# A change to a kernel

A Trainium2 kernel in raw Bass. Each change is traced through the code before it is run; then its result is given, and at the end why.

## The inputs

From the reference program:

~~~python
kernel_name = 'mk_prb_d1_jaxref_r8_3d8673'
~~~

The reference program's inputs, by name, type and shape:

~~~text
L0_attn_x: float32 [2, 1024, 256]
L0_attn_qkv_w: float32 [16, 48]
L0_attn_conv_w0: float32 [8, 1, 3, 3]
L0_attn_conv_b0: float32 [8]
L0_attn_conv_w1: float32 [8, 1, 3, 3]
L0_attn_conv_b1: float32 [8]
L0_attn_proj_w: float32 [16, 16]
L0_attn_proj_b: float32 [16]
L0_attn_ln_w: float32 [16]
L0_attn_ln_b: float32 [16]
L0_ffn_gate_weight: float32 [16, 256]
L0_ffn_e_score_correction_bias: float32 [16]
L0_ffn_gate_proj: float32 [16, 176, 256]
L0_ffn_up_proj: float32 [16, 176, 256]
L0_ffn_down_proj: float32 [16, 256, 176]
L0_ffn_shared_gate_w: float32 [352, 256]
L0_ffn_shared_up_w: float32 [352, 256]
L0_ffn_shared_down_w: float32 [256, 352]
~~~

## The kernel

This version passes the check below. Parts that the changes do not touch are left out, as marked.

~~~python
from contextlib import ExitStack
import concourse.bass as bass
from concourse import mybir
F32 = mybir.dt.float32
F32R = mybir.dt.float32r
ALU = mybir.AluOpType
ACT = mybir.ActivationFunctionType
AX = mybir.AxisListType
P = 128
B = 2
ROWS = 1024
H = 256
KT = H // P
T = B * ROWS
C = 16
TOK = H // C
WIN = 8
HD = C // 2
NE = 16
TOP = 6
I = 176
SI = 2 * I
NBLK = 4
BT = T // NBLK
TILES = BT // P
SHARED = -(-SI // P)
# ... lines 27 to 29 left out
WTILE = UP + H
SLOTS = 8
RAW = 3
LN_EPS = 1e-5
GROUPS = [(0, 3), (3, 6), (9, 6), (15, 6), (21, 4)]
COMBO = 3 * HD * P
C_QKV, C_PROJ, C_GATE = 0, 3 * C, 4 * C
C_ROW = C_GATE + KT * NE
R_BIAS, R_LNW, R_LNB, R_PB, R_CW, R_CB = 0, NE, NE + C, NE + 2 * C, NE + 3 * C, NE + 3 * C + 6 * HD
CONSTS = C_ROW + R_CB + 2 * HD
def first_unit(g):
    return sum(n for _, n in GROUPS[:g]) * NBLK
# ... lines 42 to 50 left out
class Tally:
    def __init__(self):
        self.n, self.it, self.per = 0, None, 0
    def add(self, k=1):
# ... lines 55 to 59 left out
        self.it, self.per, self.start = it, per, self.n
# ... lines 61 to 63 left out
        self.it = None
def new_splits(g, block, i):
    at = {NBLK - 2: {2: 0, 5: 1}, NBLK - 1: {2: 2, 3: 3, 4: 4, 5: 5}}.get(block, {})
    return [at[i]] if g < 4 and i in at and at[i] < GROUPS[g + 1][1] else []
def raw_loads(g, block, i):
    at = {NBLK - 2: {0: 0, 1: 1, 2: 2}, NBLK - 1: {0: 3, 1: 4, 3: 5}}.get(block, {})
    return [at[i]] if g < 4 and i in at and at[i] < GROUPS[g + 1][1] else []
def pieces(g, block, i):
    if (g, block, i) == (4, NBLK - 1, GROUPS[4][1] - 1):
        return (slice(0, BT // 2), slice(BT // 2, BT))
    return (slice(0, BT),)
def segments(tile):
    row = (tile - SHARED) * P
    e = row // I
    cut = min(P, (e + 1) * I - row)
# ... lines 79 to 81 left out
def build(nc, x, wall, consts, out):
    ctx = ExitStack()
    with ctx:
        def sb(name, shape, dt=F32):
            return ctx.enter_context(nc.sbuf_tensor(name, shape, dt))
        def sem(name):
            return ctx.enter_context(nc.semaphore(name))
        comb_dram = nc.dram_tensor("comb_dram", [NE, T], F32).ap()
        xn_dram = nc.dram_tensor("xn_dram", [P, TOK * H], F32).ap()
        xpix = sb("xpix", [P, TOK * H])
        yacc = sb("yacc", [P, TOK * H])
        xT_hi = sb("xT_hi", [P, KT, T], F32R)
        xT_lo = sb("xT_lo", [P, KT, T], F32R)
        qkv = sb("qkv", [P, 2 * B * COMBO])
        w_hi = sb("w_hi", [P, SLOTS, WTILE], F32R)
        w_lo = sb("w_lo", [P, SLOTS, WTILE], F32R)
        raw = sb("raw", [P, RAW, WTILE])
        comb = sb("comb", [P, 2, BT])
        sil = sb("sil", [P, 2, BT])
        inter = sb("inter", [P, 2, BT])
        in_hi = sb("in_hi", [P, 2, BT], F32R)
        in_lo = sb("in_lo", [P, 2, BT], F32R)
        prod = sb("prod", [P, 2, HD * P])
        cst = sb("cst", [P, CONSTS])
        ident = sb("ident", [P, P])
        mask8 = sb("mask8", [P, WIN])
# ... lines 108 to 116 stand in the diff
        mv = sb("mv", [P, TOK, 2])
        rstd = sb("rstd", [P, TOK])
        expo = sb("expo", [P, 4])
        mx = sb("mx", [P, 2, P])
        guA = [ctx.enter_context(nc.psum_tensor(f"gate{i}", [P, BT], F32)) for i in range(2)]
# ... lines 122 to 128 stand in the diff
        comb_in = [sem(f"comb_in{i}") for i in range(2)]
        masks, gen, stat, rstd_ok, shift_ok, xn_act, xn_dve = sem("masks"), sem("gen"), sem("stat"), sem("rstd_ok"), sem("shift_ok"), sem("xn_act"), sem("xn_dve")
        proj_ok, gw_ok, blk_ok, tp, hi_ok, lo_ok = sem("proj_ok"), sem("gw_ok"), sem("blk_ok"), sem("tp"), sem("hi_ok"), sem("lo_ok")
# ... lines 132 to 138 stand in the diff
        step, sub_ok, exp_ok, att_ok, attx_ok = sem("step"), sem("sub_ok"), sem("exp_ok"), sem("att_ok"), sem("attx_ok")
        at_ps, at_sb, z_ps, z_sb, sq_ok = sem("at_ps"), sem("at_sb"), sem("z_ps"), sem("z_sb"), sem("sq_ok")
        var_ok, dev_ok, rest_ok = sem("var_ok"), sem("dev_ok"), sem("rest_ok")
        row = cst[:, C_ROW:CONSTS]
        xw = xpix[:, :].rearrange("p (m w) -> p m w", m=TOK)
        attT = qkv[:, 0:4096].rearrange("p (m h r) -> p m h r", h=2, m=16)
# ... lines 145 to 185 stand in the diff
            for g in range(1, 5):
                m0, n = GROUPS[g]
                r0 = first_unit(g) - first_unit(1)
                def comb_block(b, blk, slots_new):
                    for i in range(n):
                        if not (slots_new and i < 2):
                            sp.wait_ge(t_ok, r0 + n * b + i - 1)
                        for p0, p1, e in segments(m0 + i):
                            sp.dma_start(comb[p0:p1, i % 2, :],
                                         comb_dram[e:e + 1, bass.ds(b * BT, BT)].to_broadcast([p1 - p0, BT])
                                         ).then_inc(comb_in[i % 2], 16)
                        for k in raw_loads(g, blk, i):
                            load_raw(m0 + n + k)
                comb_block(0, 0, g == 1)
                with sp.Fori(1, NBLK - 2) as b:
# ... lines 201 to 219 stand in the diff
                                    pattern=[[-1, P]], channel_multiplier=1).then_inc(masks, 1)
            nc.gpsimd.affine_select(out=mask8[:, :], in_=mask8[:, :], compare_op=ALU.is_ge, fill=0.0, base=0,
                                    pattern=[[-C, WIN]], channel_multiplier=1).then_inc(gen, 1)
            pool.wait_ge(gen, 4)
            nc.gpsimd.affine_select(out=mask8[:, :], in_=mask8[:, :], compare_op=ALU.is_ge, fill=0.0, base=C - 1,
                                    pattern=[[C, WIN]], channel_multiplier=-1).then_inc(masks, 1)
            for q in range(4):
                pool.wait_ge(stat, q + 1)
                nc.gpsimd.tensor_tensor(rstd[:, 4 * q:4 * q + 4], mv[:, 4 * q:4 * q + 4, 1], expo[:, 0:4], ALU.pow
                                        ).then_inc(rstd_ok, 1)
                pool.wait_ge(rstd_ok, q + 1)
                nc.gpsimd.tensor_tensor(mv[:, 4 * q:4 * q + 4, 0], mv[:, 4 * q:4 * q + 4, 0], rstd[:, 4 * q:4 * q + 4], ALU.mult
# ... lines 232 to 238 stand in the diff
                pool.wait_ge(ihi_ok, u + 1 + w)
# ... lines 240 to 245 stand in the diff
                    lo(u - 1, (u - 1) % 2)
                for m in early_splits(u):
                    split_lo(m)
            for g in range(1, 5):
                m0, n = GROUPS[g]
                U0 = first_unit(g)
                def unit_block(b, blk):
                    for i in range(n):
                        u = U0 + n * b + i
                        pool.wait_ge(comb_in[i % 2], (U0 - first_unit(1)) * 16 + n * 16 * b + 32 * (i // 2 + 1))
                        for w, cols in enumerate(pieces(g, blk, i)):
                            pool.wait_ge(sil_ok, u + 1 + w)
                            nc.gpsimd.tensor_tensor(sil[:, i % 2, cols], sil[:, i % 2, cols], comb[:, i % 2, cols], ALU.mult
# ... lines 259 to 267 left out
            for w, cols in enumerate(pieces(4, NBLK - 1, GROUPS[4][1] - 1)):
                lo(first_unit(5) - 1, 1, w, cols)
        @block.scalar
        def _(act):
            def split_hi(m):
                act.wait_ge(raw_in[m % RAW], 16 * (m // RAW + 1))
                if m >= SLOTS:
                    act.wait_ge(d_ok, last_unit(m - SLOTS) + 1)
# ... lines 276 to 298 stand in the diff
                bt, i, jh = n // 16, n // 2 % WIN, n % 2
                act.wait_ge(qkv_ps, n + 1)
                src = misc[n % 2][:, 0:3 * C * WIN].rearrange("p (t r d j) -> p r t d j", t=3, r=2, j=WIN)
                for br in range(2):
                    c0 = (bt * 2 + br) * COMBO
                    dst = qkv[:, c0:c0 + COMBO].rearrange("p (t d k) -> p t d k", t=3, d=HD)
                    if br == 0:
                        dst = dst[:, :, :, i * 16 + jh * 8:i * 16 + jh * 8 + 8]
                    else:
                        dst = dst.rearrange("p t d (j i) -> p i t d j", i=WIN)[:, i, :, :, jh * 8:jh * 8 + 8]
                    last = nc.scalar.activation(dst, src[:, br], ACT.Copy)
                last.then_inc(qkv_ok, 1)
            def silu(u, par, early, parts=(slice(0, BT),)):
# ... lines 312 to 316 left out
            def hi(u, par, early, parts=(slice(0, BT),)):
                if not early:
                    act.wait_ge(d_ok, u - 1)
                for w, cols in enumerate(parts):
                    act.wait_ge(m_ok, u + 1 + w)
                    nc.scalar.activation(in_hi[:, par, cols], inter[:, par, cols], ACT.Copy).then_inc(ihi_ok, 1)
            for u in range(first_unit(1)):
# ... lines 324 to 328 left out
                if u == COMB_AT + 2:
                    act.wait_ge(combT_ok, 1)
                    nc.scalar.activation(combT[:, :, :], misc[0][:, 0:2 * P].rearrange("p (h q) -> p h q", h=2),
                                         ACT.Copy).then_inc(combT_sb, 1)
                for m in early_splits(u):
                    split_hi(m)
            for g in range(1, 5):
                m0, n = GROUPS[g]
                U0 = first_unit(g)
                def unit_block(b, blk, extra):
                    for i in range(n):
# ... lines 340 to 342 left out
                        for k in new_splits(g, blk, i):
                            split_hi(m0 + n + k)
                        if g == 2 and i == 1:
                            act.wait_ge(sub_ok, b + 1)
                            sc = xpix[:, bass.ds(b * 1024, 1024)]
# ... lines 348 to 350 left out
                def late_step(s):
                    if s in ATTX_AT:
                        bt = ATTX_AT.index(s)
                        act.wait_ge(att_ok, 2 * bt + 2)
                        for br in range(2):
                            cb = 2 * bt + br
                            src = qkv[:, cb * COMBO:cb * COMBO + HD * P]
                            dst = xpix[:, bt * 2048:(bt + 1) * 2048].rearrange(
                                "p (i j r d) -> p r d i j", i=WIN, j=16, r=2)[:, br]
                            if br == 0:
                                src = src.rearrange("p (d i j) -> p d i j", d=HD, i=WIN)
                            else:
                                src = src.rearrange("p (d j i) -> p d i j", d=HD, i=WIN)
                            nc.scalar.activation(dst, src, ACT.Copy).then_inc(attx_ok, 1)
# ... lines 365 to 374 stand in the diff
                        act.wait_ge(z_ps, j + 1)
                        nc.scalar.activation(xpix[:, j * 512:(j + 1) * 512], misc[j % 2][:, :], ACT.Square).then_inc(sq_ok, 1)
                    if s == DEV_AT:
                        act.wait_ge(var_ok, 1)
                        nc.scalar.activation(prod[:, 0, 0:2 * P], mx[:, :, :].rearrange("p h t -> p (h t)"), ACT.Sqrt
# ... lines 380 to 382 left out
                        unit_block(b, 0, None)
                    unit_block(NBLK - 2, NBLK - 2, None)
                    unit_block(NBLK - 1, NBLK - 1, (lambda s: late_step(s - n * (NBLK - 1))) if g == 3 else None)
                else:
                    for b in range(NBLK):
# ... lines 388 to 403 stand in the diff
                for k in range(KT):
                    last = nc.tensor.transpose(turn[j % len(turn)][:, k * P:(k + 1) * P], xw[:, j, k * P:(k + 1) * P],
                                               ident[:, :])
                last.then_inc(tp, 1)
            pe.wait_ge(hi_ok, TOK)
            pe.wait_ge(lo_ok, TOK)
            pe.wait_ge(gw_ok, 1)
            for c in range(TOK):
                for a, xs in enumerate((xT_hi, xT_lo)):
                    for k in range(KT):
                        last = nc.tensor.matmul(ps_y[:, c * 32:c * 32 + 32], xs[:, k, c * P:(c + 1) * P], gw2[:, k, :],
                                                start=(c == 0 and a == 0 and k == 0), stop=(a == 1 and k == 1),
                                                skip_group_check=True)
            last.then_inc(logit_ok, 1)
            def qkv_job(n):
                bt, i, jh = n // 16, n // 2 % WIN, n % 2
                if n == 0:
                    pe.wait_ge(blk_ok, 1)
# ... lines 422 to 428 stand in the diff
                if not early:
                    pe.wait_ge(m_ok, u - 1)
                pe.wait_ge(wsplit_lo, tile + 1)
                s = tile % SLOTS
                for a, (ps, done) in enumerate(((guA[par], g_ps), (guB[par], u_ps))):
                    for k in range(KT):
                        w0 = (a * KT + k) * P
                        for q, (ws, xs) in enumerate(((w_hi, xT_hi), (w_hi, xT_lo), (w_lo, xT_hi))):
                            last = nc.tensor.matmul(ps[:, :], ws[:, s, w0:w0 + P], xs[:, k, bass.ds(b * BT, BT)],
                                                    start=(k == 0 and q == 0), stop=(k == KT - 1 and q == 2))
                    last.then_inc(done, 1)
            def down(tile, u, par, first, final, blocks_before, parts=1):
# ... lines 441 to 443 left out
                for t in range(TILES):
                    if t % (TILES // parts) == 0:
                        pe.wait_ge(ilo_ok, u + 1 + t * parts // TILES)
                    for q, (xs, ws) in enumerate(((in_hi, w_hi), (in_hi, w_lo), (in_lo, w_hi))):
                        last = nc.tensor.matmul(ps_y[:, t * H:(t + 1) * H], xs[:, par, t * P:(t + 1) * P],
                                                ws[:, s, UP:WTILE], start=(first and q == 0 and t % 2 == 0),
                                                stop=(final and q == 2), skip_group_check=True)
                    if parts > 1 and t == TILES // 2 - 1:
                        last.then_inc(half_ok, 1)
                return last
# ... lines 454 to 456 left out
            for g in range(5):
                m0, n = GROUPS[g]
                U0 = first_unit(g)
                def body(b, last_block, before_down, behind_down):
                    for i in range(n):
# ... lines 462 to 464 left out
                        elif not last_block:
# ... lines 466 to 472 left out
                        last = down(m0 + i, u, par, i == 0, i == n - 1, before,
                                    len(pieces(g, NBLK - 1 if last_block else 0, i)))
                        last.then_inc(d_ok, 1)
# ... lines 476 to 480 left out
                def first_late(s):
                    for n_job in qkv_jobs(s)[2:]:
                        qkv_job(n_job)
                    if s == COMB_AT:
                        pe.wait_ge(route_ok, 1)
                        pe.wait_ge(qkv_ok, 32)
                        for h in range(2):
                            last = nc.tensor.transpose(misc[0][:, h * P:(h + 1) * P], prod[:, 1, h * P:(h + 1) * P], ident[:, :])
                        last.then_inc(combT_ok, 1)
                def transpose_attention(j):
                    bt, i = divmod(j, WIN)
                    pe.wait_ge(attx_ok, 2 * bt + 2)
                    if j >= 2:
                        pe.wait_ge(at_sb, j - 1)
                    for h in range(2):
                        a0 = bt * 2048 + i * 256 + h * P
                        last = nc.tensor.transpose(misc[j % 2][:, h * P:(h + 1) * P], xpix[:, a0:a0 + P], ident[:, :])
                    last.then_inc(at_ps, 1)
                def project(j):
                    if j == 0:
                        pe.wait_ge(proj_ok, 1)
# ... lines 502 to 510 stand in the diff
                    last.then_inc(z_ps, 1)
                def tail_early(s):
                    for j in transposes_at(s)[:2]:
                        transpose_attention(j)
                    for j in projections_at(s)[:1]:
# ... lines 516 to 535 left out
        def _(dve):
            mine = Tally()
            def do(ins):
                ins.then_inc(step, 1)
                mine.add()
            def settle():
                dve.wait_ge(step, mine.value())
            def tt(o, a, b, op):
# ... lines 544 to 551 stand in the diff
                    do(nc.vector.bn_aggr(mv[:, j, :], stats[:, j, :]))
                settle()
                do(nc.vector.tensor_scalar(mv[:, 4 * q:4 * q + 4, 0], mv[:, 4 * q:4 * q + 4, 0], -1.0, None, ALU.mult))
                nc.vector.tensor_scalar_add(mv[:, 4 * q:4 * q + 4, 1], mv[:, 4 * q:4 * q + 4, 1], LN_EPS).then_inc(stat, 1)
# ... lines 556 to 562 stand in the diff
                norms(q)
            dve.wait_ge(cst_in, 16)
            gate = cst[:, C_GATE:C_GATE + KT * NE].rearrange("p (k e) -> p k e", k=KT)
            do(nc.vector.tensor_copy(gw2[:, :, 0:NE], gate))
            settle()
            nc.vector.tensor_tensor(gw2[:, :, NE:2 * NE], gate, gw2[:, :, 0:NE].bitcast(F32), ALU.subtract
                                    ).then_inc(gw_ok, 1)
# ... lines 570 to 576 stand in the diff
                low(j)
            dve.wait_ge(masks, 3)
            blk = prod[:, 1, 0:3 * C * WIN]
            tt(blk.rearrange("p (c j) -> p c j", j=WIN),
               cst[:, C_QKV:C_QKV + 3 * C].unsqueeze(2).to_broadcast([P, 3 * C, WIN]),
               mask8[:, :].unsqueeze(1).to_broadcast([P, 3 * C, WIN]), ALU.mult)
            settle()
            do(nc.vector.tensor_copy(blk_hi[:, :], blk))
            settle()
            nc.vector.tensor_tensor(blk_lo[:, :], blk, blk_hi[:, :].bitcast(F32), ALU.subtract).then_inc(blk_ok, 1)
            for a, part in enumerate((cst[:, C_PROJ:C_PROJ + C], row[:, R_PB:R_PB + C])):
                mean = stats[:, 0, a:a + 1]
                settle()
                do(nc.vector.tensor_reduce(mean, part, AX.X, ALU.add))
                settle()
                do(nc.vector.tensor_scalar(mean, mean, 1.0 / C, None, ALU.mult))
                settle()
                do(nc.vector.tensor_scalar(part, part, mean, None, ALU.subtract))
# ... lines 595 to 607 stand in the diff
                return area(a, 256).rearrange("p (c e) -> p c e", e=NE)
            LOG, SC, SFC, SEL, COMB = 0, 256, 512, 768, 1024
            PAIR, GS, GR, SUM = 1280, 1280 + 384, 1280 + 448, 1280 + 512
            dve.wait_ge(logit_ok, 1)
            lg = ps_y[:, 0:512].rearrange("p (c h e) -> p h c e", h=2, e=NE)
            do(nc.vector.tensor_copy(ce(LOG), lg[:, 0]))
            settle()
            nc.vector.tensor_tensor(ce(LOG), lg[:, 1], ce(LOG), ALU.add).then_inc(sig_in, 1)
            routing = []
            def later(make):
                def run_it():
                    settle()
                    do(make())
                routing.append(run_it)
            row_bias = row[:, R_BIAS:R_BIAS + NE].unsqueeze(1).to_broadcast([P, TOK, NE])
            def choice():
                dve.wait_ge(sig_ok, 1)
                do(nc.vector.tensor_tensor(ce(SFC), ce(SC), row_bias, ALU.add))
# ... lines 626 to 628 left out
            for to, left, right in ((slice(0, 2), slice(0, 2), slice(2, 4)), (slice(2, 4), slice(0, 4, 2), slice(1, 4, 2)),
                                    (slice(4, 5), slice(0, 1), slice(3, 4)), (slice(5, 6), slice(1, 2), slice(2, 3))):
                later(lambda to=to, left=left, right=right: nc.vector.tensor_tensor(
                    pr[:, :, to], v[:, :, left], v[:, :, right], ALU.add))
            later(lambda: nc.vector.tensor_reduce(area(GS, 64), pr, AX.X, ALU.max))
            def ranks(values, n, dst):
                beats = xpix[:, 0:TOK * n * n].rearrange("p (c e f) -> p c e f", c=TOK, e=n)
                def compare(e):
                    mine_e = values[:, :, e:e + 1]
                    if e:
                        do(nc.vector.tensor_tensor(beats[:, :, e, 0:e], values[:, :, 0:e],
                                                   mine_e.to_broadcast([P, TOK, e]), ALU.is_ge))
                    else:
                        settle()
                        dve.wait_ge(xn_out, 16)
                    do(nc.vector.tensor_tensor(beats[:, :, e, e:n], values[:, :, e:n],
                                               mine_e.to_broadcast([P, TOK, n - e]), ALU.is_gt))
                for e in range(n):
                    routing.append(lambda e=e: compare(e))
                for c in range(0, TOK, 8):
                    later(lambda c=c: nc.vector.tensor_reduce(dst[:, c:c + 8], beats[:, c:c + 8], AX.X, ALU.add))
# ... lines 650 to 652 left out
            later(lambda: nc.vector.tensor_tensor(v, v, gr.unsqueeze(2).to_broadcast([P, 64, 4]), ALU.mult))
            ranks(ce(SFC), NE, ce(SEL))
            later(lambda: nc.vector.tensor_scalar(ce(SEL), ce(SEL), float(TOP), None, ALU.is_lt))
            later(lambda: nc.vector.tensor_tensor(ce(SEL), ce(SEL), ce(SC), ALU.mult))
            total = area(SUM, 16)
            later(lambda: nc.vector.tensor_reduce(total, ce(SEL), AX.X, ALU.add))
            later(lambda: nc.vector.tensor_scalar_add(total, total, 1e-20))
            later(lambda: nc.vector.reciprocal(total, total))
            later(lambda: nc.vector.tensor_tensor(ce(SEL), ce(SEL), total.unsqueeze(2).to_broadcast([P, TOK, NE]), ALU.mult))
            def weights():
                settle()
                nc.vector.tensor_scalar(area(COMB, 256).rearrange("p (e c) -> p c e", e=NE), ce(SEL), 2.5, None, ALU.mult
                                        ).then_inc(route_ok, 1)
            routing.append(weights)
            def mult(u, par, early, routed, parts=(slice(0, BT),)):
# ... lines 668 to 670 left out
                for w, cols in enumerate(parts):
# ... lines 672 to 675 left out
                    nc.vector.tensor_tensor(inter[:, par, cols], guB[par][:, cols], sil[:, par, cols], ALU.mult
                                            ).then_inc(m_ok, 1)
            def y_sum(b, tiles_done, last=False):
                dve.wait_ge(d_ok, tiles_done)
                acc = yacc[:, bass.ds(b * 1024, 1024)]
                nc.vector.tensor_tensor(acc, ps_y[:, :], acc, ALU.add).then_inc(y_ok, 1)
            def add_to_sum(b, tokens, sums, signal=step):
                acc = yacc[:, b * 1024:(b + 1) * 1024].rearrange("p (c t) -> p c t", c=TILES)
                dve.wait_ge(y_ok, sums)
                settle()
                ins = nc.vector.tensor_tensor(acc, acc, tokens.rearrange("p (t c) -> p c t", c=C)[:, TILES * b:TILES * b + TILES, :],
                                              ALU.add)
                if signal is step:
                    do(ins)
                else:
# ... lines 691 to 697 stand in the diff
                for i in range(3):
                    u = 3 * b + i
# ... lines 700 to 706 stand in the diff
                    for q in X_SUM_AT.get(u, ()):
                        add_to_sum(q, xpix, NBLK - 1)
                    for _ in range(ROUTE_PLAN[u] if u < len(ROUTE_PLAN) else 0):
                        routing.pop(0)()
            assert not routing
            def parts(b):
                c = b * COMBO
                q = qkv[:, bass.ds(c, 1024)]
                k = qkv[:, bass.ds(c + 1024, 1024)]
                vv = qkv[:, bass.ds(c + 2048, 1024)]
                s = xpix[:, bass.ds(b * 1024, 1024)]
# ... lines 718 to 721 left out
            def score_ops(b):
                q, k, _, s = parts(b)
                ops = []
                s4 = s.rearrange(kwq, k=WIN, q=WIN)
                for d in range(HD):
# ... lines 727 to 729 left out
                    a0 = qd.unsqueeze(1).to_broadcast([P, WIN, 16, WIN])
                    a1 = kd.unsqueeze(3).to_broadcast([P, WIN, 16, WIN])
                    ops.append((lambda to=to, a0=a0, a1=a1: tt(to, a0, a1, ALU.mult)))
                    if d:
                        ops.append((lambda d=d: tt(s, s, prod[:, d % 2, :], ALU.add)))
                return ops
            def soft_ops(b):
                q, _, vv, s = parts(b)
# ... lines 738 to 740 left out
                tm = mx[:, 0, :]
                def top():
                    settle()
                    do(nc.vector.tensor_reduce(tm, st, AX.X, ALU.max))
                def sub():
                    settle()
                    nc.vector.tensor_tensor(sk, sk, tm.unsqueeze(1).to_broadcast([P, WIN, P]), ALU.subtract
# ... lines 748 to 753 left out
            def lepe_ops(b, br):
                _, v3, q3, p3 = soft_ops(b)
                taps = row[:, R_CW:R_CW + 6 * HD].rearrange("p (r t d) -> p r t d", r=2, t=3)[:, br]
                bias = row[:, R_CB:R_CB + 2 * HD].rearrange("p (r d) -> p r d", r=2)[:, br]
                def wide(ap, n):
                    return ap.unsqueeze(2).to_broadcast([P, HD, n])
                q2, v2, p2 = (t.rearrange("p d w t -> p d (w t)") for t in (q3, v3, p3))
                ops = [lambda: tt(q2, v2, wide(taps[:, 1], P), ALU.mult),
                       lambda: tt(q2, q2, wide(bias, P), ALU.add)]
                for t, (o, i) in ((0, (slice(1, 8), slice(0, 7))), (2, (slice(0, 7), slice(1, 8)))):
                    ops.append(lambda t=t: tt(p2, v2, wide(taps[:, t], P), ALU.mult))
                    ops.append(lambda o=o, i=i: tt(q3[:, :, :, o], q3[:, :, :, o], p3[:, :, :, i], ALU.add))
                return ops
            def norm_ops(b):
                _, _, _, s = parts(b)
                sk = s.rearrange("p (k t) -> p k t", k=WIN)
                st = s.rearrange("p (k t) -> p t k", k=WIN)
                rs = mx[:, 1, :]
                def total():
                    dve.wait_ge(exp_ok, b + 1)
                    settle()
                    do(nc.vector.tensor_reduce(rs, st, AX.X, ALU.add))
                def inv():
                    settle()
                    do(nc.vector.reciprocal(rs, rs))
                return [total, inv, lambda: tt(sk, sk, rs.unsqueeze(1).to_broadcast([P, WIN, P]), ALU.mult)]
            def value_ops(b, ks, end):
                q, _, vv, s = parts(b)
                ops = []
                for n, k in enumerate(ks):
# ... lines 784 to 786 left out
                    a0 = pk.unsqueeze(1).to_broadcast([P, HD, 16, WIN])
                    a1 = vk.unsqueeze(3).to_broadcast([P, HD, 16, WIN])
                    ops.append((lambda to=to, a0=a0, a1=a1: tt(to, a0, a1, ALU.mult)))
                    if end and n == len(ks) - 1:
                        def fin(k=k):
                            settle()
                            nc.vector.tensor_tensor(q, q, prod[:, k % 2, :], ALU.add).then_inc(att_ok, 1)
# ... lines 794 to 798 left out
            for g in range(1, 4):
                m0, n = GROUPS[g]
                U0 = first_unit(g)
                def unit_block(b, br):
# ... lines 803 to 814 left out
                    for i in range(n):
                        u = U0 + n * b + i
                        mult(u, i % 2, False, True)
# ... lines 818 to 820 left out
                        for _ in range(plan[i]):
# ... lines 822 to 832 left out
            Zt = Z.rearrange("p (t c) -> p t c", c=C)
            var = mx[:, :, :].rearrange("p h t -> p (h t)")
            dev, newton = prod[:, 0, 0:2 * P], prod[:, 1, 0:2 * P]
            sums = 4 * NBLK - 1
            def late_ops(s):
                ops = []
                for j in projections_at(s - 2):
                    def scaled(j=j):
                        dve.wait_ge(sq_ok, j + 1)
                        nc.vector.tensor_tensor(Zt[:, 32 * j:32 * j + 32, :], misc[j % 2][:, :].rearrange("p (t c) -> p t c", c=C),
                                                row[:, R_LNW:R_LNW + C].unsqueeze(1).to_broadcast([P, 32, C]), ALU.mult
                                                ).then_inc(z_sb, 1)
                    def square_sum(j=j):
                        do(nc.vector.tensor_reduce(var[:, 32 * j:32 * j + 32],
                                                   xpix[:, j * 512:(j + 1) * 512].rearrange("p (t c) -> p t c", c=C), AX.X, ALU.add))
                    ops += [scaled, square_sum]
                if s == DEV_AT - 1:
                    def variance():
                        settle()
                        nc.vector.tensor_scalar(var, var, 1.0 / C, LN_EPS, ALU.mult, ALU.add).then_inc(var_ok, 1)
                    ops.append(variance)
                if s == DEV_AT:
                    def inverse():
                        dve.wait_ge(dev_ok, 1)
                        do(nc.vector.reciprocal(dev, dev))
                        tt(newton, dev, dev, ALU.mult)
                        tt(newton, newton, var, ALU.mult)
                        settle()
                        do(nc.vector.tensor_scalar(newton, newton, -0.5, 1.5, ALU.mult, ALU.add))
                        tt(dev, dev, newton, ALU.mult)
                    ops.append(inverse)
                if s in NORM_AT:
                    for q in NORM_AT[s]:
                        def normed(q=q):
                            dve.wait_ge(z_sb, 8)
                            part = Zt[:, 64 * q:64 * q + 64, :]
                            tt(part, part, dev[:, 64 * q:64 * q + 64].unsqueeze(2).to_broadcast([P, 64, C]), ALU.mult)
# ... lines 870 to 875 left out
            for s in range(n * NBLK):
                b, i = divmod(s, n)
                mult(U0 + s, i % 2, False, True, pieces(4, b, i))
                if i == 1:
                    settle()
# ... lines 881 to 884 left out
            settle()
            for h, (signal, count) in enumerate(((half_ok, 1), (d_ok, first_unit(5)))):
                dve.wait_ge(signal, count)
                acc = yacc[:, (NBLK - 1) * 1024 + h * 512:(NBLK - 1) * 1024 + (h + 1) * 512]
                nc.vector.tensor_tensor(acc, ps_y[:, h * 512:(h + 1) * 512], acc, ALU.add).then_inc(y_ok, 1)
COMB_AT = 8
# ... lines 891 to 897 stand in the diff
ATTX_AT = (0, 7)
DEV_AT = 16
# ... lines 900 to 906 stand in the diff
    import numpy as np
    import concourse.bacc as bacc
    from concourse.bass_utils import run_bass_kernel_spmd as run
    a = {k: np.asarray(v) for k, v in inputs.items()}
    f = np.float32
    def tiles_up(w):
        w = np.concatenate([w, np.zeros((-len(w) % P, H), w.dtype)])
        return w.reshape(-1, P, KT, P).transpose(0, 3, 2, 1)
    def tiles_down(w):
        w = np.concatenate([w, np.zeros((-len(w) % P, H), w.dtype)])
        return w.reshape(-1, P, H)
    g = np.concatenate([tiles_up(a["L0_ffn_shared_gate_w"]), tiles_up(a["L0_ffn_gate_proj"].reshape(-1, H))])
    u = np.concatenate([tiles_up(a["L0_ffn_shared_up_w"]), tiles_up(a["L0_ffn_up_proj"].reshape(-1, H))])
    d = np.concatenate([tiles_down(a["L0_ffn_shared_down_w"].T),
                        tiles_down(a["L0_ffn_down_proj"].transpose(0, 2, 1).reshape(-1, H))])
    wall = np.ascontiguousarray(np.concatenate([g.reshape(MT, P, KT * P), u.reshape(MT, P, KT * P), d], axis=2))
    taps = np.stack([a["L0_attn_conv_w0"][:, 0, 1, :].T, a["L0_attn_conv_w1"][:, 0, :, 1].T])
    vec = np.concatenate([a["L0_ffn_e_score_correction_bias"], a["L0_attn_ln_w"], a["L0_attn_ln_b"], a["L0_attn_proj_b"],
                          taps.reshape(-1), a["L0_attn_conv_b0"], a["L0_attn_conv_b1"]])
    gate = a["L0_ffn_gate_weight"].T.reshape(KT, P, NE).transpose(1, 0, 2).reshape(P, KT * NE)
# ... lines 927 to 932 left out
    o = nc.dram_tensor("out", (B, ROWS, H), F32, kind="ExternalOutput").ap()
    build(nc, *args, o)
    r = run(nc, [arrays], core_ids=[0])
    return r.results[0]["out"]
~~~

## The check

Each version is built for the chip and then run in the instruction-level simulator with its race detector on. The run must end, and the outputs must be finite and agree with the reference within bounds. A version can fail by a data race, a semaphore race, a deadlock, NaN or inf, wrong values, a read of memory that it has not written, or a refusal by the build. The simulator fills memory that was never written with NaN and refuses most reads of bytes that still belong to an earlier tile.

## Change 1, to the kernel above

~~~diff
--- before.py
+++ after.py
@@ -108,9 +108,8 @@
         blk_hi = sb("blk_hi", [P, 3 * C * WIN], F32R)
         blk_lo = sb("blk_lo", [P, 3 * C * WIN], F32R)
         pblk = sb("pblk", [P, P])
-        prow_hi = sb("prow_hi", [1, P], F32R)
-        prow_lo = sb("prow_lo", [1, P], F32R)
-        ones = sb("ones", [1, P], F32R)
+        prow = sb("prow", [2, P], F32R)
+        ones = sb("ones", [2, P], F32R)
         gw2 = sb("gw2", [P, KT, 2 * NE], F32R)
         combT = sb("combT", [P, 2, P])
         stats = sb("stats", [P, TOK, 6])
@@ -122,7 +121,7 @@
         guB = [ctx.enter_context(nc.psum_tensor(f"up{i}", [P, BT], F32)) for i in range(2)]
         ps_y = ctx.enter_context(nc.psum_tensor("ps_y", [P, TILES * H], F32))
         misc = [ctx.enter_context(nc.psum_tensor(f"misc{i}", [P, 512], F32)) for i in range(2)]
-        x_in = [sem(f"x_in{i}") for i in range(4)]
+        x_in = [sem(f"x_in{i}") for i in range(len(XCHUNKS))]
         cst_in, yacc_in, xn_out, comb_out = sem("cst_in"), sem("yacc_in"), sem("xn_out"), sem("comb_out")
         xn_in, out_done = sem("xn_in"), sem("out_done")
         raw_in = [sem(f"raw_in{i}") for i in range(RAW)]
@@ -132,7 +131,7 @@
         logit_ok, sig_in, sig_ok, route_ok, combT_ok, combT_sb = (
             sem("logit_ok"), sem("sig_in"), sem("sig_ok"), sem("route_ok"), sem("combT_ok"), sem("combT_sb"))
         qkv_ps, qkv_ok = sem("qkv_ps"), sem("qkv_ok")
-        wsplit_hi, wsplit_lo = sem("wsplit_hi"), sem("wsplit_lo")
+        pool_hi, wsplit_hi, wsplit_lo = sem("pool_hi"), sem("wsplit_hi"), sem("wsplit_lo")
         g_ps, u_ps, sil_ok, t_ok, m_ok, ihi_ok, ilo_ok = (
             sem("g_ps"), sem("u_ps"), sem("sil_ok"), sem("t_ok"), sem("m_ok"), sem("ihi_ok"), sem("ilo_ok"))
         d_ok, half_ok, y_ok = sem("d_ok"), sem("half_ok"), sem("y_ok")
@@ -145,41 +144,39 @@
         Z = qkv[:, 4096:8192]
         x_pix = x.rearrange("b (k m) w -> (b k) (m w)", m=TOK)
         def lanes(ap, j):
-            return ap.rearrange("p k (w a b e i) -> p i a k b w e", a=4, b=B, e=2, i=4)[:, j // 4, j % 4]
+            return ap.rearrange("p k (c a q i b) -> p i a k b c q", a=4, q=4, i=4, b=B)[:, j // 4, j % 4]
         def lane_runs():
-            return [(64 * l + 16 * a + 8 * b, b, slice(32 * l + a, 32 * l + 32, 4))
-                    for l in range(2) for a in range(4) for b in range(B)]
-        def last_block(p0, s, r):
+            return [(slice(32 * a + b, 32 * a + 32, 2), b, slice(a, 64, 4)) for a in range(4) for b in range(B)]
+        def last_block(run, s, r):
             return (out[s].rearrange("(c r) w -> r c w", c=C)[r, TILES * (NBLK - 1):C, :],
-                    yacc[p0:p0 + WIN, (NBLK - 1) * 1024:NBLK * 1024].rearrange("p (c w) -> p c w", w=H))
+                    yacc[run, (NBLK - 1) * 1024:NBLK * 1024].rearrange("p (c w) -> p c w", w=H))
         turn = [misc[0], misc[1], guA[0], guA[1], guB[0], guB[1]]
         block = ctx.enter_context(nc.Block())
         @block.sync
         def _(sp):
             def load_raw(m):
                 if m >= RAW:
-                    sp.wait_ge(wsplit_hi, m - RAW + 1)
                     sp.wait_ge(wsplit_lo, m - RAW + 1)
                 sp.dma_start(raw[:, m % RAW, :], wall[m]).then_inc(raw_in[m % RAW], 16)
-            for q in range(4):
-                sp.dma_start(xpix[:, q * 1024:(q + 1) * 1024], x_pix[:, q * 1024:(q + 1) * 1024]).then_inc(x_in[q], 16)
-                if q == 0:
+            for n, (j0, j1) in enumerate(XCHUNKS):
+                sp.dma_start(xpix[:, j0 * H:j1 * H], x_pix[:, j0 * H:j1 * H]).then_inc(x_in[n], 16)
+                if n == 1:
                     sp.dma_start(cst[:, :], consts).then_inc(cst_in, 16)
             for m in range(RAW):
                 load_raw(m)
-            sp.wait_ge(xn_act, 12)
-            sp.wait_ge(xn_dve, 4)
+            sp.wait_ge(xn_act, DVE_ROWS)
+            sp.wait_ge(xn_dve, TOK - DVE_ROWS)
             sp.dma_start(xn_dram, xpix[:, :]).then_inc(xn_out, 16)
             load_raw(RAW)
-            for p0, b, r in lane_runs():
-                sp.dma_start(yacc[p0:p0 + WIN, :].rearrange("p (c w) -> p c w", c=C),
+            for run, b, r in lane_runs():
+                sp.dma_start(yacc[run, :].rearrange("p (c w) -> p c w", c=C),
                              x[b].rearrange("(c r) w -> r c w", c=C)[r]).then_inc(yacc_in, 16)
             for m in range(RAW + 1, GROUPS[1][0] + GROUPS[1][1]):
                 load_raw(m)
             sp.wait_ge(route_ok, 1)
             sp.wait_ge(xn_out, 16)
-            for p0, b, r in lane_runs():
-                sp.dma_start(xpix[p0:p0 + WIN, :], xn_dram[64 * b:64 * b + 64, :][r]).then_inc(xn_in, 16)
+            for run, b, r in lane_runs():
+                sp.dma_start(xpix[run, :], xn_dram[64 * b:64 * b + 64, :][r]).then_inc(xn_in, 16)
             sp.wait_ge(combT_sb, 1)
             sp.dma_start(comb_dram.rearrange("(h e) (c p) -> (e c) h p", h=2, p=P), combT[:, :, :]).then_inc(comb_out, 16)
             sp.wait_ge(comb_out, 16)
@@ -201,19 +198,19 @@
                     comb_block(b, 1, False)
                 for b in (NBLK - 2, NBLK - 1):
                     comb_block(b, b, False)
-            for p0, s, r in lane_runs():
+            for run, s, r in lane_runs():
                 sp.wait_ge(rest_ok, NBLK - 1)
                 sp.dma_start(out[s].rearrange("(c r) w -> r c w", c=C)[r, 0:TILES * (NBLK - 1), :],
-                             yacc[p0:p0 + WIN, 0:(NBLK - 1) * 1024].rearrange("p (c w) -> p c w", w=H)).then_inc(out_done, 16)
+                             yacc[run, 0:(NBLK - 1) * 1024].rearrange("p (c w) -> p c w", w=H)).then_inc(out_done, 16)
             sp.wait_ge(y_ok, 5 * NBLK + 1)
-            for p0, s, r in lane_runs()[0::2]:
-                sp.dma_start(*last_block(p0, s, r)).then_inc(out_done, 16)
-            sp.wait_ge(out_done, 16 * 16 * 2)
+            for run, s, r in lane_runs()[0::2]:
+                sp.dma_start(*last_block(run, s, r)).then_inc(out_done, 16)
+            sp.wait_ge(out_done, 2 * 16 * 8)
         @block.gpsimd
         def _(pool):
             nc.gpsimd.memset(ident[:, :], 0.0).then_inc(gen, 1)
             nc.gpsimd.memset(mask8[:, :], 1.0).then_inc(gen, 1)
-            nc.gpsimd.memset(mx[0:1, 0, :], 1.0).then_inc(masks, 1)
+            nc.gpsimd.memset(mx[0:2, 0, :], 1.0).then_inc(masks, 1)
             nc.gpsimd.memset(expo[:, :], -0.5).then_inc(gen, 1)
             pool.wait_ge(gen, 3)
             nc.gpsimd.affine_select(out=ident[:, :], in_=ident[:, :], compare_op=ALU.not_equal, fill=1.0, base=0,
@@ -232,7 +229,10 @@
                                         ).then_inc(shift_ok, 1)
             def split_lo(m):
                 s = m % SLOTS
-                pool.wait_ge(wsplit_hi, m + 1)
+                if m < POOL_TILES:
+                    pool.wait_ge(pool_hi, m + 1)
+                else:
+                    pool.wait_ge(wsplit_hi, m + 1 - POOL_TILES)
                 nc.gpsimd.tensor_tensor(w_lo[:, s, :], raw[:, m % RAW, :], w_hi[:, s, :].bitcast(F32), ALU.subtract
                                         ).then_inc(wsplit_lo, 1)
             def lo(u, par, w=0, cols=slice(0, BT)):
@@ -240,6 +240,9 @@
                 nc.gpsimd.tensor_tensor(in_lo[:, par, cols], inter[:, par, cols], in_hi[:, par, cols].bitcast(F32), ALU.subtract
                                         ).then_inc(ilo_ok, 1)
             for m in range(RAW):
+                if m < POOL_TILES:
+                    pool.wait_ge(raw_in[m], 16)
+                    nc.gpsimd.tensor_copy(w_hi[:, m, :], raw[:, m, :]).then_inc(pool_hi, 1)
                 split_lo(m)
             for u in range(first_unit(1)):
                 if u:
@@ -276,23 +279,23 @@
                 nc.scalar.activation(w_hi[:, m % SLOTS, :], raw[:, m % RAW, :], ACT.Copy).then_inc(wsplit_hi, 1)
             def norm(q):
                 act.wait_ge(shift_ok, q + 1)
-                for j in range(4 * q, 4 * q + 4):
+                for j in range(4 * q, min(4 * q + 4, DVE_ROWS)):
                     nc.scalar.activation(xw[:, j, :], xw[:, j, :], ACT.Identity, bias=mv[:, j, 0:1], scale=rstd[:, j:j + 1]
                                          ).then_inc(xn_act, 1)
             def high(j):
                 act.wait_ge(tp, j + 1)
                 for k in range(KT):
-                    src = turn[j % len(turn)][:, k * P:(k + 1) * P].rearrange("p (b w e) -> p b w e", b=B, e=2)
+                    src = turn[j % len(turn)][:, k * P:(k + 1) * P].rearrange("p (b c q) -> p b c q", b=B, q=4)
                     last = nc.scalar.activation(lanes(xT_hi, j)[:, k], src, ACT.Copy)
                 last.then_inc(hi_ok, 1)
             norm(0)
             norm(1)
             for j in range(TOK):
-                if j == 4:
-                    norm(2)
+                if j in (4, 8):
+                    norm(j // 4 + 1)
                 high(j)
-                if j in WSPLIT_AT:
-                    split_hi(WSPLIT_AT.index(j))
+            for m in range(POOL_TILES, RAW):
+                split_hi(m)
             act.wait_ge(sig_in, 1)
             nc.scalar.activation(prod[:, 0, 256:512], prod[:, 0, 0:256], ACT.Sigmoid).then_inc(sig_ok, 1)
             def qkv_store(n):
@@ -365,10 +368,10 @@
                     for j in transposes_at(s - 2):
                         bt, i = divmod(j, WIN)
                         act.wait_ge(at_ps, j + 1)
-                        for f in range(2):
-                            src = misc[j % 2][:, 0:2 * P].rearrange("p (g n f a) -> p f g n a", g=4, n=WIN, f=2)[:, f]
-                            dst = qkv[:, 0:4096].rearrange("p (v a g f e b n) -> p v e b f g n a", v=4, a=4, g=4, f=2, e=2, b=B
-                                                           )[:, i % 4, i // 4, bt, f]
+                        for l in range(2):
+                            src = misc[j % 2][:, 0:2 * P].rearrange("p (h c a l) -> p l h c a", h=2, a=4, l=2)[:, l]
+                            dst = qkv[:, 0:4096].rearrange("p (v a h l e c b) -> p v e b l h c a", v=4, a=4, h=2, l=2, e=2, b=B
+                                                           )[:, i % 4, i // 4, bt, l]
                             last_copy = nc.scalar.activation(dst, src, ACT.Copy)
                         last_copy.then_inc(at_sb, 1)
                     for j in projections_at(s - 2):
@@ -388,16 +391,16 @@
                         unit_block(b, b, lambda s: late_step(LATE + s))
             hi(first_unit(5) - 1, 1, False, pieces(4, NBLK - 1, GROUPS[4][1] - 1))
             act.wait_ge(y_ok, 5 * NBLK + 1)
-            for p0, s, r in lane_runs()[1::2]:
-                nc.scalar.dma_start(*last_block(p0, s, r)).then_inc(out_done, 16)
+            for run, s, r in lane_runs()[1::2]:
+                nc.scalar.dma_start(*last_block(run, s, r)).then_inc(out_done, 16)
         @block.tensor
         def _(pe):
             pe.wait_ge(masks, 3)
             for j in range(TOK):
-                if j < 12:
+                if j < DVE_ROWS:
                     pe.wait_ge(xn_act, j + 1)
                 else:
-                    pe.wait_ge(xn_dve, j - 11)
+                    pe.wait_ge(xn_dve, j - DVE_ROWS + 1)
                 if j >= len(turn):
                     pe.wait_ge(hi_ok, j + 1 - len(turn))
                     pe.wait_ge(lo_ok, j + 1 - len(turn))
@@ -422,7 +425,7 @@
                 if n >= 2:
                     pe.wait_ge(qkv_ok, n - 1)
                 for q, (xs, ws) in enumerate(((xT_hi, blk_hi), (xT_lo, blk_hi), (xT_hi, blk_lo))):
-                    last = nc.tensor.matmul(misc[n % 2][:, 0:3 * C * WIN], xs[:, jh, 8 * bt + i:T:16], ws[:, :],
+                    last = nc.tensor.matmul(misc[n % 2][:, 0:3 * C * WIN], xs[:, jh, 2 * i + bt:T:16], ws[:, :],
                                             start=(q == 0), stop=(q == 2))
                 last.then_inc(qkv_ps, 1)
             def gate_up(tile, b, u, par, early):
@@ -502,9 +505,8 @@
                         pe.wait_ge(at_sb, 16)
                     if j >= 2:
                         pe.wait_ge(z_sb, j - 1)
-                    for q, bias in enumerate((prow_hi, prow_lo)):
-                        nc.tensor.matmul(misc[j % 2][:, :], ones[0:1, :], bias[0:1, :].unsqueeze(1).to_broadcast([1, 4, P]),
-                                         start=(q == 0), stop=False, skip_group_check=True)
+                    nc.tensor.matmul(misc[j % 2][:, :], ones[:, :], prow[:, :].unsqueeze(1).to_broadcast([2, 4, P]),
+                                     start=True, stop=False, skip_group_check=True)
                     for c in range(4):
                         last = nc.tensor.matmul(misc[j % 2][:, c * P:(c + 1) * P], attT[:, 2 * j + c // 2, c % 2], pblk[:, :],
                                                 start=False, stop=True, skip_group_check=True)
@@ -544,8 +546,9 @@
                 settle()
                 do(nc.vector.tensor_tensor(o, a, b, op))
             def norms(q):
-                dve.wait_ge(x_in[q], 16)
                 for j in range(4 * q, 4 * q + 4):
+                    if j in [j0 for j0, _ in XCHUNKS]:
+                        dve.wait_ge(x_in[[j0 for j0, _ in XCHUNKS].index(j)], 16)
                     do(nc.vector.bn_stats(stats[:, j, :], xw[:, j, :]))
                 settle()
                 for j in range(4 * q, 4 * q + 4):
@@ -556,7 +559,7 @@
             def low(j):
                 dve.wait_ge(hi_ok, j + 1)
                 for k in range(KT):
-                    src = turn[j % len(turn)][:, k * P:(k + 1) * P].rearrange("p (b w e) -> p b w e", b=B, e=2)
+                    src = turn[j % len(turn)][:, k * P:(k + 1) * P].rearrange("p (b c q) -> p b c q", b=B, q=4)
                     last = nc.vector.tensor_tensor(lanes(xT_lo, j)[:, k], src, lanes(xT_hi, j)[:, k].bitcast(F32), ALU.subtract)
                 last.then_inc(lo_ok, 1)
             for q in range(4):
@@ -570,7 +573,7 @@
             for j in range(4):
                 low(j)
             dve.wait_ge(shift_ok, 4)
-            for j in range(12, TOK):
+            for j in range(DVE_ROWS, TOK):
                 nc.vector.tensor_scalar(xw[:, j, :], xw[:, j, :], rstd[:, j:j + 1], mv[:, j, 0:1], ALU.mult, ALU.add
                                         ).then_inc(xn_dve, 1)
             for j in range(4, TOK):
@@ -595,13 +598,16 @@
             tt(pblk[:, :].rearrange("p (j c) -> p j c", c=C),
                cst[:, C_PROJ:C_PROJ + C].unsqueeze(1).to_broadcast([P, WIN, C]),
                mask8[:, :].unsqueeze(2).to_broadcast([P, WIN, C]), ALU.mult)
-            do(nc.vector.tensor_copy(ones[0:1, :], mx[0:1, 0, :]))
-            bias_row = row[0:1, R_PB:R_PB + C].unsqueeze(1).to_broadcast([1, WIN, C])
-            do(nc.vector.tensor_copy(prow_hi[0:1, :].rearrange("p (j c) -> p j c", c=C), bias_row))
+            do(nc.vector.tensor_copy(ones[:, :], mx[0:2, 0, :]))
+            hi_row, lo_row = (mx[0:2, 1, n * C:(n + 1) * C] for n in range(2))
+            do(nc.vector.tensor_copy(prow[:, 0:C], row[0:2, R_PB:R_PB + C]))
+            tt(lo_row, row[0:2, R_PB:R_PB + C], prow[:, 0:C].bitcast(F32), ALU.subtract)
+            do(nc.vector.tensor_scalar(hi_row, prow[:, 0:C].bitcast(F32), ident[0:2, 0:1], None, ALU.mult))
             settle()
-            nc.vector.tensor_tensor(prow_lo[0:1, :].rearrange("p (j c) -> p j c", c=C), bias_row,
-                                    prow_hi[0:1, :].bitcast(F32).rearrange("p (j c) -> p j c", c=C), ALU.subtract
-                                    ).then_inc(proj_ok, 1)
+            do(nc.vector.tensor_scalar(lo_row, lo_row, ident[0:2, 1:2], None, ALU.mult))
+            settle()
+            nc.vector.tensor_tensor(prow[:, :].rearrange("p (j c) -> p j c", c=C), hi_row.unsqueeze(1).to_broadcast([2, WIN, C]),
+                                    lo_row.unsqueeze(1).to_broadcast([2, WIN, C]), ALU.add).then_inc(proj_ok, 1)
             def area(a, n):
                 return prod[:, a // 1024, a % 1024:a % 1024 + n]
             def ce(a):
@@ -691,7 +697,7 @@
                     ins.then_inc(signal, 1)
             def add_ln_b(q):
                 if q == 0:
-                    dve.wait_ge(xn_in, 16 * 16)
+                    dve.wait_ge(xn_in, 16 * 8)
                 part = xpix[:, q * 1024:(q + 1) * 1024].rearrange("p (t c) -> p t c", c=C)
                 tt(part, part, row[:, R_LNB:R_LNB + C].unsqueeze(1).to_broadcast([P, 64, C]), ALU.add)
             for b in range(NBLK):
@@ -700,7 +706,7 @@
                     mult(u, u % 2, u < 2, False)
                     if b and i == 1:
                         if b == 1:
-                            dve.wait_ge(yacc_in, 16 * 16)
+                            dve.wait_ge(yacc_in, 16 * 8)
                         y_sum(b - 1, 3 * b)
                     for q in LN_B_AT.get(u, ()):
                         add_ln_b(q)
@@ -891,7 +897,9 @@
 ROUTE_PLAN = (7, 9, 5, 4, 4, 5, 5)
 LN_B_AT = {8: (0, 1), 9: (2, 3)}
 X_SUM_AT = {10: (0, 1), 11: (2, 3)}
-WSPLIT_AT = (7, 11, 15)
+XCHUNKS = ((0, 2), (2, 4), (4, 8), (8, 12), (12, 16))
+DVE_ROWS = 14
+POOL_TILES = 2
 def qkv_jobs(s):
     return range(4 * s, 4 * s + 4) if 0 <= s < 8 else range(0)
 LATE = GROUPS[3][1]
@@ -900,7 +908,7 @@
 NORM_AT = {16: (0,), 17: (1, 2), 18: (3,)}
 Z_SUM_AT = {18: (0,), 19: (1, 2), 20: (3,)}
 def transposes_at(s):
-    return {1: range(0, 4), 2: range(4, 8), 8: range(8, 12), 9: range(12, 16)}.get(s, range(0))
+    return {2: range(0, 4), 3: range(4, 8), 8: range(8, 12), 9: range(12, 16)}.get(s, range(0))
 def projections_at(s):
     return {10: range(0, 2), 11: range(2, 4), 12: range(4, 6), 13: range(6, 8)}.get(s, range(0))
 def kernel(**inputs):
~~~

### Trace

1. The diff in order.
   - SBUF: `prow_hi`, `prow_lo` and `ones` [1, P] become `prow` and `ones` [2, P].
   - Semaphores: `x_in` has five entries and `pool_hi` is new.
   - `lanes`, `lane_runs` and `last_block` get a new lane order, with partition slices of step 2.
   - SP: `load_raw` loses its `wsplit_hi` wait, x arrives in five chunks, and `xn_act`/`xn_dve` counts change. There are 8 lane DMAs in place of 16.
   - Pool: the `mx` memset covers two rows, tiles 0 and 1 get a Pool `tensor_copy` into `w_hi`, and the waits of `split_lo` change.
   - ACT: `norm` goes up to row 13, the `high` view changes, only tile 2 is split up front, and the attention copies get new views.
   - PE: row waits, qkv column start, one bias matmul.
   - DVE: chunk waits, `low` view, rows 14 and 15, `prow` construction, two counts.
   - Constants: `transposes_at` moves from 1, 2 to 2, 3.

2. Is the new lane order the same in `lanes` and `lane_runs`? After the transpose the source column is 64b + 4c + q, holding token 64c + 16q + j with j = 4i + a. The destination column is 128c + 32a + 8q + 2i + b. So tile c, lane 32a + 8q + 2i + b holds r = 16q + 4i + a. `lane_runs` gives partition 32a + b + 2n and r = a + 4n. With n = 4q + i the partition is 32a + 8q + 2i + b, the same. Sizes: slice(97, 128, 2) has 16 entries and slice(3, 64, 4) has 16. The eight runs cover all 128 partitions once.

3. The qkv job takes columns `2 * i + bt:T:16`, the last start being 15, with 128 columns. Lane bits 1 to 3 are i' + 4(q % 2), and bit 0 is the batch. Writing r = 32l + 4i + a, output row index is 8c + 2a + l. Formerly it was 8c + 4l + a. Attention itself works inside a partition, so only the way back depends on this order.

4. The way back: `"p (h c a l) -> p l h c a"` with h=2, a=4, l=2 leaves c = 16, and the column is 128h + 8c + 2a + l, as step 3 gives. The destination is 1024v + 256a + 128h + 64l + 32e + 2c + b, with c = 4096/256 = 16. Both sides have shape [p, 2, 16, 4]. `attT` reads m = 4v + a and row 64l + 32e + 2c + b. Token 64c + 32l + 16e + m means pixel row k = 4c + 2l + e. The lane for k by step 2 is 32(k % 4) + 2(k // 4) + b = 32(2l + e) + 2c + b, which is identical. Z therefore lines up with `xpix` and `yacc`.

5. Counts. `yacc_in` and `xn_in`: 8 DMAs of 16 each, waits of 16 * 8. `out_done`: 8 for the first blocks, 4 by SP and 4 by ACT, 16 * 16 = 256 = 2 * 16 * 8. Only full totals are waited for, so shared semaphores tell no lie.

6. Can the step-2 partition slices mis-address or race? The Trainium skill (DMA: Bandwidth & Descriptors) states that a DMA takes the partition from dim 0 alone, and here the step of two rows is in dim 0, with the later dims inside the row. The unit-step demand in the SBUF page concerns compute engines; none gets these slices. Runs for b = 0 and b = 1 interleave without sharing a partition, so their bytes are disjoint.

7. Norm rows. ACT does `norm(0)`, `norm(1)`, `norm(2)` at j = 4 and `norm(3)` at j = 8, the last clipped to rows 12 and 13: total 14. PE waits `xn_act` 14 for row 13 and `xn_dve` 1, 2 for rows 14, 15. SP waits 14 and 2. Could this stop? `norm(3)` needs `shift_ok` 4, which Pool gives after the four `stat` increments; DVE does all of these before any `low`. PE at row 6 needs `hi_ok` 1 and `lo_ok` 1, both reachable. DVE's rows 14, 15 come after `low(3)`, needing `hi_ok` 4 and `shift_ok` 4. No cycle.
   The chunk starts 0, 2, 4, 8, 12 each meet their own wait in `norms`, so every row is covered.

8. Weight splits. Pool: m = 0 waits `raw_in[0]` 16, copies, `pool_hi` 1, then subtract waits 1. m = 1 likewise with 2. m = 2 waits `wsplit_hi` 1, given by ACT's `split_hi(2)` after `high(15)`. m = 3 waits 2, the second ACT increment. The offset stays right. Did the removed SP wait guard ACT's read of `raw`? `load_raw(3)` waits `wsplit_lo` 1, whose subtract waited for the hi copy of the same tile; for tile 5, `wsplit_lo` 3 follows `wsplit_hi` 1. The guard is implied by the chain. `load_raw(3)` cannot add to `raw_in[0]` before Pool has passed its 16, so that wait has one meaning.
   PE waits `wsplit_lo`, which follows `pool_hi`. Pool touches only SBUF.

9. Bias rows. `masks` 3 covers the `mx` memset and `ident`. The mean subtraction of the R_PB part is settled by the `tt` that makes `pblk`. Then `prow[:, 0:16]` = rounded bias on two partitions; the next `tt` settles before computing `lo_row`. `hi_row` = prow * ident column 0 gives (hi, 0); that read of `prow` also follows the settle. A settle, then `lo_row` times ident column 1 gives (0, lo). Another settle, then the sum writes row 0 = hi and row 1 = lo over all 128 columns. Every byte read was written. The old content of `prow` is read by no instruction still open.
   Later `mx` writes by DVE come long after the last read, with many settled instructions on the same in-order engine between them.

10. Projection: `ones` [2, 128] against `prow` broadcast to [2, 4, 128] is a K = 2 matmul with 512 columns, one bank, `start=True`. It sums hi + lo over all elements, and the `pblk` matmuls then add. Same value as the two former matmuls.

11. Transposes one step later: j = 0..3 at s = 2, j = 4..7 at s = 3; copies at 4 and 5, still inside group 3's six steps. Their source `xpix[:, 0:2048]` is next overwritten by squares from s = 12. The destination 0:4096 lies in combos 0 and 1 (up to 6144), finished at `att_ok` 2. The bodies of the PE calls are partly left out, but the whole pattern only shifts.

12. Space falls in free bytes. The riskiest new access is the interleaved DMA into `yacc` and `xpix`, closed by the dim-0 step and the disjoint runs of `lane_runs`. Lane algebra, counts and waits all close, so the forecast is that the version passes, with the remaining doubt on how strided partitions are handled.

Verdict before the run: it passes the check (chance of passing: 86 in 100).

### Result

The version passed the check.

## Why change 1 passed

A near version failed with a semaphore race:

~~~text
SemaphoreRace: Activation (I-1091) increments semaphore 137:wsplit_hi from 2 to 3 and is not ordered after Pool (I-495)'s wait for it >= 1, which can be met by Pool (I-493) (incremented it to 1) and also by this update: on hardware the wait may pass after either.
~~~

From that version to this one:

~~~diff
--- before.py
+++ after.py
@@ -132,5 +132,5 @@
             sem("logit_ok"), sem("sig_in"), sem("sig_ok"), sem("route_ok"), sem("combT_ok"), sem("combT_sb"))
         qkv_ps, qkv_ok = sem("qkv_ps"), sem("qkv_ok")
-        wsplit_hi, wsplit_lo = sem("wsplit_hi"), sem("wsplit_lo")
+        pool_hi, wsplit_hi, wsplit_lo = sem("pool_hi"), sem("wsplit_hi"), sem("wsplit_lo")
         g_ps, u_ps, sil_ok, t_ok, m_ok, ihi_ok, ilo_ok = (
             sem("g_ps"), sem("u_ps"), sem("sil_ok"), sem("t_ok"), sem("m_ok"), sem("ihi_ok"), sem("ilo_ok"))
@@ -157,5 +157,4 @@
             def load_raw(m):
                 if m >= RAW:
-                    sp.wait_ge(wsplit_hi, m - RAW + 1)
                     sp.wait_ge(wsplit_lo, m - RAW + 1)
                 sp.dma_start(raw[:, m % RAW, :], wall[m]).then_inc(raw_in[m % RAW], 16)
@@ -231,5 +230,8 @@
             def split_lo(m):
                 s = m % SLOTS
-                pool.wait_ge(wsplit_hi, m + 1)
+                if m < POOL_TILES:
+                    pool.wait_ge(pool_hi, m + 1)
+                else:
+                    pool.wait_ge(wsplit_hi, m + 1 - POOL_TILES)
                 nc.gpsimd.tensor_tensor(w_lo[:, s, :], raw[:, m % RAW, :], w_hi[:, s, :].bitcast(F32), ALU.subtract
                                         ).then_inc(wsplit_lo, 1)
@@ -241,5 +243,5 @@
                 if m < POOL_TILES:
                     pool.wait_ge(raw_in[m], 16)
-                    nc.gpsimd.tensor_copy(w_hi[:, m, :], raw[:, m, :]).then_inc(wsplit_hi, 1)
+                    nc.gpsimd.tensor_copy(w_hi[:, m, :], raw[:, m, :]).then_inc(pool_hi, 1)
                 split_lo(m)
             for u in range(first_unit(1)):
~~~

The place most likely to break is the weight split. Tiles 0 and 1 are now rounded by Pool, while tile 2 and later tiles are rounded by ACT. The near version counted both on one semaphore: Pool's copy ended in `.then_inc(wsplit_hi, 1)`, and ACT's `split_hi(2)` did the same. In `split_hi(2)` ACT waits only for `raw_in[2]`, and its earlier waits, such as `shift_ok` and `tp`, do not depend on Pool's first copy or on Pool having passed its `wsplit_hi` wait, so nothing orders the increment after Pool's wait for `wsplit_hi` >= 1 or after the increment of Pool's copy that this wait counts. The message says exactly that: Pool (I-493) or the Activation update (I-1091) can meet that wait. The rule is that an update that could meet a wait must be ordered after it or after the increments that it counts.

The passing version gives Pool its own counter, `pool_hi`. `split_lo` waits for `pool_hi` at m + 1 when `m < POOL_TILES`, and otherwise for `wsplit_hi` at `m + 1 - POOL_TILES`. Each semaphore then has one producer: tile 2 needs ACT's first increment and tile 3 its second.

SP's old wait on `wsplit_hi` would no longer match the new count. It is also unneeded, because `wsplit_lo` for a tile follows that tile's high copy.

Stale data in the near version on a chip was not run. Copy and subtract cover the same partitions on Pool, and the Trainium skill's GPSIMD page warns about partitions written by a different core.

The trace in hindsight. The forecast was right. Step 8 decided it. It traced `pool_hi` 1 and 2 for tiles 0 and 1, `wsplit_hi` 1 and 2 for tiles 2 and 3, and the chain through `wsplit_lo` that makes the removed SP wait redundant. All of these recount correctly. It tested for a single meaning only on `raw_in[0]` and never said why Pool and ACT must not share a counter, which is the near version's fault; step 12 put the main risk on the interleaved DMA instead. Step 11 rested on left-out PE calls for the shifted transposes. The pass settles, for the simulator, the doubts over step-2 partition slices, the lane order and the shifted schedule.

To carry over. When part of a job moves to a second engine, check whether both engines increment one semaphore that is waited on by count; if the other engine's increment is ordered neither after the wait nor after the increments that the wait counts, it can meet that wait in place of the intended one. Recount every remaining wait on each counter after a split.
